# A change to a kernel

A Trainium2 kernel in Tile. Each change is traced through the code before it is run; then its result is given, and at the end why.

## The inputs

From the reference program:

~~~python
kernel_name = 'mk_sandwich_d2_jaxref_r4_773f9b'
~~~

The reference program's inputs, by name, type and shape:

~~~text
L0_attn_hidden_states: float32 [4, 512, 512]
L0_attn_in_proj_w: float32 [1024, 512]
L0_attn_gate_proj_w: float32 [1024, 512]
L0_attn_out_proj_w: float32 [512, 1024]
L0_attn_conv_weight: float32 [1024, 4]
L0_attn_conv_bias: float32 [1024]
L0_attn_dt_w: float32 [16, 64]
L0_attn_dt_b: float32 [16]
L0_attn_A_log: float32 [16, 64]
L0_attn_B: float32 [16, 64]
L0_attn_C: float32 [16, 64]
L0_attn_D: float32 [16, 64]
L0_ffn_gate_weight: float32 [8, 512]
L0_ffn_gate_up_weights: float32 [8, 704, 512]
L0_ffn_down_weights: float32 [8, 512, 352]
L0_ffn_shared_gate_up: float32 [1408, 512]
L0_ffn_shared_down: float32 [512, 704]
L1_attn_Wq: float32 [512, 2048]
L1_attn_Wk: float32 [512, 2048]
L1_attn_Wv: float32 [512, 2048]
L1_attn_Wa: float32 [512, 16]
L1_attn_ba: float32 [16]
L1_attn_Wb: float32 [512, 16]
L1_attn_bb: float32 [16]
L1_attn_Wg: float32 [512, 2048]
L1_attn_Wo: float32 [2048, 512]
L1_attn_qcw: float32 [2048, 4]
L1_attn_qcb: float32 [2048]
L1_attn_kcw: float32 [2048, 4]
L1_attn_kcb: float32 [2048]
L1_attn_vcw: float32 [2048, 4]
L1_attn_vcb: float32 [2048]
L1_attn_ln_w: float32 [128]
L1_attn_ln_b: float32 [128]
L1_ffn_switch_w: float32 [8, 262144]
L1_ffn_switch_b: float32 [8]
L1_ffn_w1: float32 [8, 32, 32]
L1_ffn_b1: float32 [8, 32]
L1_ffn_w2: float32 [8, 32, 32]
L1_ffn_b2: float32 [8, 32]
L1_ffn_w3: float32 [512, 512]
L1_ffn_b3: float32 [512]
~~~

## The kernel

This version passes the check below.

~~~python
from contextlib import ExitStack
import numpy as np
import concourse.bass as bass
import concourse.tile as tile
from concourse import mybir
from concourse._compat import with_exitstack
F32 = mybir.dt.float32
AF = mybir.ActivationFunctionType
ALU = mybir.AluOpType
AX = mybir.AxisListType
P = 128
B, S, D = 4, 512, 512
NT = B * S // P
TPB = S // P
KD = D // P
EPS = 1e-5
CI, H1 = 1024, 16
NCT = CI // P
E, F, NX = 8, 352, 10
FCH = [(0, 128), (128, 128), (256, 96)]
H2, CP = 16, P + 1
NPAIR = H2 // 2
LEVELS = [2, 4, 8, 16, 32, 64]
E2, HD = 8, 32
def _constants():
    i = np.arange(P)
    eye = np.eye(P)
    parts = {"ident": eye, "neg": -eye}
    row, col = i[:, None], i[None, :]
    parts["first"] = (col % 2 == 1) & (row == col - 1)
    parts["levels"] = np.concatenate(
        [((row // s) % 2 == 1) & (col // s == row // s - 1) for s in LEVELS], axis=1
    )
    dpad = np.zeros((P, TPB, CP))
    dpad[i, :, i + 1] = 1.0
    parts["dpad"] = dpad.reshape(P, -1)
    parts["block"] = row // HD == col // HD
    parts["ones"] = np.ones((P, P))
    parts["key"] = np.broadcast_to(E - np.arange(E), (P, E))
    pad1 = np.zeros((P, TPB, CP))
    pad1[:, :, 0] = 1.0
    parts["pad1"] = pad1.reshape(P, -1)
    at, n = {}, 0
    for name, a in parts.items():
        at[name] = (n, n + a.shape[1])
        n += a.shape[1]
    sel = np.zeros((H1, NCT, P))
    for ct in range(NCT):
        for half in range(2):
            sel[2 * ct + half, ct, half * 64 : (half + 1) * 64] = 1.0
    packed = np.concatenate([np.asarray(a, np.float32) for a in parts.values()], axis=1)
    return packed, at, sel.reshape(H1, -1).astype(np.float32)
CONST, AT, SEL = _constants()
@with_exitstack
def network(ctx: ExitStack, tc: tile.TileContext, a: dict, out: bass.AP, last: int = 4):
    nc = tc.nc
    glob = ctx.enter_context(tc.tile_pool(name="glob", bufs=1))
    small = ctx.enter_context(tc.tile_pool(name="small", bufs=4))
    psum = ctx.enter_context(tc.tile_pool(name="psum", bufs=1, space=bass.MemoryType.PSUM))
    dram = ctx.enter_context(tc.tile_pool(name="dram", bufs=2, space=bass.MemoryType.DRAM))
    def ps(tag, shape=(P, 512)):
        return psum.tile(list(shape), F32, tag=tag, name=tag, bufs={"mm": 3, "tr": 3, "sq": 2}[tag])
    x_in = a["x"].rearrange("(i p) d -> i p d", p=P)
    x = [glob.tile([P, D], F32, tag=f"x{i}", name=f"x{i}") for i in range(NT)]
    for i in range(TPB):
        nc.sync.dma_start(x[i], x_in[i])
    const = glob.tile([P, CONST.shape[1]], F32, tag="const", name="const")
    nc.scalar.dma_start(const, a["const"])
    for i in range(TPB, NT):
        nc.sync.dma_start(x[i], x_in[i])
    def c(name):
        lo, hi = AT[name]
        return const[:, lo:hi]
    ident, ones = c("ident"), c("ones")
    mhalf = glob.tile([P, 1], F32, tag="mhalf", name="mhalf")
    nc.gpsimd.memset(mhalf, -0.5)
    def stats(srcs, eps, tag):
        n = len(srcs)
        mv = small.tile([P, n, 2], F32, tag=f"mv{tag}", name="mv")
        for j, src in enumerate(srcs):
            st = small.tile([P, 6], F32, tag="st", name="st")
            nc.vector.bn_stats(st, src)
            nc.vector.bn_aggr(mv[:, j, :], st)
        rs = small.tile([P, n], F32, tag=f"rs{tag}", name="rs")
        nc.gpsimd.tensor_scalar(rs, mv[:, :, 1], eps, None, ALU.add)
        nc.gpsimd.tensor_tensor(rs, rs, mhalf.to_broadcast([P, n]), ALU.pow)
        return mv, rs
    def normalise(dst, src, mv, rs, j):
        nc.vector.tensor_scalar(
            dst, src, mv[:, j, 0:1], rs[:, j : j + 1], ALU.subtract, ALU.mult
        )
    def transposed(dst, src, i):
        tp = ps("tr")
        for k in range(KD):
            nc.tensor.transpose(tp[:, k * P : (k + 1) * P], src[:, k * P : (k + 1) * P], ident)
        nc.scalar.copy(dst[:, :, i * P : (i + 1) * P], tp.rearrange("p (k t) -> p k t", k=KD))
    def norm_transposed(pool, dst, b):
        tiles = [x[b * TPB + i] for i in range(TPB)]
        mv, rs = stats(tiles, EPS, "x")
        for i in range(TPB):
            xn = pool.tile([P, D], F32, tag="xn", name="xn", bufs=2)
            normalise(xn, tiles[i], mv, rs, i)
            transposed(dst, xn, i)
    def residual(pool, i, y):
        mv, rs = stats([y], EPS, "r")
        yn = pool.tile([P, D], F32, tag="xn", name="yn", bufs=2)
        normalise(yn, y, mv, rs, 0)
        nc.gpsimd.tensor_tensor(x[i], x[i], yn, ALU.add)
    def project(dst, w, xT, n=KD):
        for k in range(n):
            nc.tensor.matmul(dst, lhsT=w(k), rhs=xT[:, k, :], start=k == 0, stop=k == n - 1)
    def conv_silu(pool, dst, p, w, bias):
        cv = pool.tile([P, S], F32, tag="cv", name="cv", bufs=2)
        nc.scalar.activation(cv, p, AF.Identity, bias=bias, scale=w[:, 3:4])
        for j in range(1, 4):
            nc.vector.scalar_tensor_tensor(
                cv[:, j:], p[:, : S - j], w[:, 3 - j : 4 - j], cv[:, j:], ALU.mult, ALU.add
            )
        sg = pool.tile([P, S], F32, tag="sg", name="sg", bufs=2)
        nc.scalar.activation(sg, cv, AF.Sigmoid)
        nc.gpsimd.tensor_tensor(dst, cv, sg, ALU.mult)
    def top2(pool, logits, g):
        def t(tag, shape):
            return pool.tile(shape, F32, tag=tag, name=tag, bufs=1)
        def bc(v):
            return v.unsqueeze(2).to_broadcast([P, g, E])
        key = c("key").unsqueeze(1).to_broadcast([P, g, E])
        m = t("t2m", [P, g])
        nc.vector.tensor_reduce(m, logits, AX.X, ALU.max)
        e = t("t2e", [P, g, E])
        nc.vector.tensor_tensor(e, logits, bc(m), ALU.subtract)
        nc.scalar.activation(e, e, AF.Exp)
        ri = t("t2r", [P, g])
        nc.vector.tensor_reduce(ri, e, AX.X, ALU.add)
        nc.vector.reciprocal(ri, ri)
        hots, cur = [], e
        for k in range(2):
            mk = t(f"t2mk{k}", [P, g])
            nc.vector.tensor_reduce(mk, cur, AX.X, ALU.max)
            kk = t(f"t2kk{k}", [P, g, E])
            nc.vector.tensor_tensor(kk, cur, bc(mk), ALU.is_equal)
            nc.vector.tensor_tensor(kk, kk, key, ALU.mult)
            km = t(f"t2km{k}", [P, g])
            nc.vector.tensor_reduce(km, kk, AX.X, ALU.max)
            hot = t(f"t2h{k}", [P, g, E])
            nc.vector.tensor_tensor(hot, kk, bc(km), ALU.is_equal)
            hots.append(hot)
            if k == 0:
                cur = t("t2c", [P, g, E])
                nc.vector.scalar_tensor_tensor(cur, hot, -2.0, e, ALU.mult, ALU.add)
        return e, ri, hots
    def state_space():
        with tc.tile_pool(name="w1", bufs=1) as wp, tc.tile_pool(name="s1", bufs=2) as sp:
            prm = wp.tile([P, a["p1"].shape[1]], F32, tag="prm", name="prm")
            nc.scalar.dma_start(prm, a["p1"])
            sel = wp.tile([H1, NCT * P], F32, tag="sel", name="sel")
            nc.scalar.dma_start(sel, a["sel"])
            w_in = wp.tile([P, KD, CI], F32, tag="w_in", name="w_in")
            w_gate = wp.tile([P, KD, CI], F32, tag="w_gate", name="w_gate")
            w_out = wp.tile([P, NCT, D], F32, tag="w_out", name="w_out")
            for w, name in ((w_in, "w_in"), (w_gate, "w_gate")):
                src = a[name].rearrange("(k p) c -> p k c", p=P)
                for k in range(KD):
                    nc.scalar.dma_start(w[:, k, :], src[:, k, :])
            src = a["w_out"].rearrange("(k p) d -> p k d", p=P)
            for k in range(0, NCT, 2):
                nc.scalar.dma_start(w_out[:, k : k + 2, :], src[:, k : k + 2, :])
            cw = prm[:, 0:32].rearrange("p (c k) -> p c k", k=4)
            cb, al, Bc, Cc, Dc = (prm[:, 32 + 8 * j : 40 + 8 * j] for j in range(5))
            dtw = prm[:, 72:200].rearrange("p (c h) -> p c h", h=H1)
            dtb = prm[:H1, 200:201]
            A = wp.tile([P, NCT], F32, tag="A", name="A")
            nc.scalar.activation(A, al, AF.Exp)
            nc.vector.tensor_scalar(A, A, -1.0, None, ALU.mult)
            for b in range(B):
                xT = sp.tile([P, KD, S], F32, tag="xT", name="xT")
                norm_transposed(sp, xT, b)
                X = []
                for ct in range(NCT):
                    p = ps("mm")
                    project(p, lambda k: w_in[:, k, ct * P : (ct + 1) * P], xT)
                    xc = sp.tile([P, S], F32, tag="X", name="X", bufs=12)
                    conv_silu(sp, xc, p, cw[:, ct, :], cb[:, ct : ct + 1])
                    X.append(xc)
                zp = ps("sq")[:H1, :]
                for ct in range(NCT):
                    nc.tensor.matmul(
                        zp, lhsT=dtw[:, ct, :], rhs=X[ct], start=ct == 0, stop=ct == NCT - 1
                    )
                dt = softplus(sp, zp, dtb)
                G = []
                for ct in range(NCT):
                    p = ps("mm")
                    project(p, lambda k: w_gate[:, k, ct * P : (ct + 1) * P], xT)
                    g = sp.tile([P, S], F32, tag="G", name="G", bufs=10)
                    nc.scalar.activation(g, p, AF.Sigmoid)
                    G.append(g)
                for ct in range(NCT):
                    one = slice(ct, ct + 1)
                    dp = ps("tr")
                    nc.tensor.matmul(
                        dp, lhsT=sel[:, ct * P : (ct + 1) * P], rhs=dt, start=True, stop=True
                    )
                    da = sp.tile([P, S], F32, tag="da", name="da")
                    nc.scalar.activation(da, dp, AF.Exp, scale=A[:, one])
                    u = sp.tile([P, S], F32, tag="u", name="u")
                    nc.vector.scalar_tensor_tensor(u, dp, Bc[:, one], X[ct], ALU.mult, ALU.mult)
                    st = sp.tile([P, S], F32, tag="state", name="state")
                    nc.vector.tensor_tensor_scan(st, da, u, 0.0, ALU.mult, ALU.add)
                    dx = sp.tile([P, S], F32, tag="dx", name="dx")
                    nc.scalar.activation(dx, X[ct], AF.Identity, scale=Dc[:, one])
                    nc.vector.scalar_tensor_tensor(dx, st, Cc[:, one], dx, ALU.mult, ALU.add)
                    nc.gpsimd.tensor_tensor(G[ct], dx, G[ct], ALU.mult)
                for i in range(TPB):
                    po = ps("sq")
                    for ct in range(NCT):
                        nc.tensor.matmul(
                            po,
                            lhsT=G[ct][:, i * P : (i + 1) * P],
                            rhs=w_out[:, ct, :],
                            start=ct == 0,
                            stop=ct == NCT - 1,
                        )
                    residual(sp, b * TPB + i, po)
    def softplus(pool, zp, bias):
        def t(tag):
            return pool.tile([H1, S], F32, tag=tag, name=tag, bufs=1)
        z, w, s, q, r = t("sz"), t("sw"), t("ss"), t("sq_"), t("sr")
        nc.vector.tensor_scalar(z, zp, bias, None, ALU.add)
        nc.scalar.activation(w, zp, AF.Abs, bias=bias)
        nc.scalar.activation(w, w, AF.Exp, scale=-1.0)
        nc.vector.tensor_scalar(s, w, 2.0, None, ALU.add)
        nc.vector.reciprocal(s, s)
        nc.vector.tensor_tensor(s, s, w, ALU.mult)
        nc.vector.tensor_tensor(q, s, s, ALU.mult)
        nc.vector.tensor_scalar(r, q, 1.0 / 17.0, None, ALU.mult)
        for n in (15, 13, 11, 9, 7, 5, 3):
            nc.vector.scalar_tensor_tensor(r, r, 1.0 / n, q, ALU.add, ALU.mult)
        nc.vector.scalar_tensor_tensor(r, r, 1.0, s, ALU.add, ALU.mult)
        nc.vector.tensor_scalar(z, z, 0.0, 0.5, ALU.max, ALU.mult)
        nc.vector.tensor_tensor(r, r, z, ALU.add)
        dt = pool.tile([H1, S], F32, tag="dt", name="dt", bufs=2)
        nc.vector.tensor_scalar(dt, r, 2.0, None, ALU.mult)
        return dt
    def experts():
        with tc.tile_pool(name="w2", bufs=2) as wp, tc.tile_pool(name="s2", bufs=1) as sp:
            wr = sp.tile([P, KD, E], F32, tag="wr", name="wr")
            nc.scalar.dma_start(wr, a["wr"].rearrange("p (k e) -> p k e", k=KD))
            def weights(j):
                gu = wp.tile([P, KD, 2 * F], F32, tag="gu", name="gu")
                src = a["gu"][j].rearrange("(k p) f -> p k f", p=P)
                for k in range(0, KD, 2):
                    nc.sync.dma_start(gu[:, k : k + 2, :], src[:, k : k + 2, :])
                dn = wp.tile([P, len(FCH), D], F32, tag="dn", name="dn")
                for f, (lo, n) in enumerate(FCH):
                    nc.sync.dma_start(dn[:n, f, :], a["dn"][j, lo : lo + n, :])
                return gu, dn
            xT = [sp.tile([P, KD, S], F32, tag=f"xT{b}", name=f"xT{b}") for b in range(B)]
            y = [sp.tile([P, D], F32, tag=f"y{i}", name=f"y{i}") for i in range(NT)]
            for b in range(B):
                norm_transposed(sp, xT[b], b)
            lg = ps("sq")[:, : NT * E]
            for i in range(NT):
                for k in range(KD):
                    nc.tensor.matmul(
                        lg[:, i * E : (i + 1) * E],
                        lhsT=xT[i // TPB][:, k, (i % TPB) * P : (i % TPB + 1) * P],
                        rhs=wr[:, k, :],
                        start=k == 0,
                        stop=k == KD - 1,
                    )
            e, ri, hots = top2(sp, lg.rearrange("p (i e) -> p i e", e=E), NT)
            comb = sp.tile([P, NT, E], F32, tag="comb", name="comb")
            nc.vector.tensor_tensor(comb, hots[0], hots[1], ALU.add)
            nc.vector.tensor_tensor(comb, comb, e, ALU.mult)
            nc.vector.tensor_tensor(
                comb, comb, ri.unsqueeze(2).to_broadcast([P, NT, E]), ALU.mult
            )
            for j in range(NX):
                gu, dn = weights(j)
                for b in range(B):
                    act = sp.tile([P, len(FCH), S], F32, tag="act", name="act", bufs=2)
                    for f, (lo, n) in enumerate(FCH):
                        pg, pu = ps("mm"), ps("mm")
                        project(pg[:n], lambda k: gu[:, k, lo : lo + n], xT[b])
                        project(pu[:n], lambda k: gu[:, k, F + lo : F + lo + n], xT[b])
                        sl = sp.tile([P, S], F32, tag="sl", name="sl", bufs=3)
                        nc.scalar.activation(sl[:n], pg[:n], AF.Silu)
                        nc.vector.tensor_tensor(act[:n, f, :], sl[:n], pu[:n], ALU.mult)
                    for t in range(TPB):
                        i = b * TPB + t
                        pd = ps("tr")
                        for f, (lo, n) in enumerate(FCH):
                            nc.tensor.matmul(
                                pd,
                                lhsT=act[:n, f, t * P : (t + 1) * P],
                                rhs=dn[:n, f, :],
                                start=f == 0,
                                stop=f == len(FCH) - 1,
                            )
                        if j == 0:
                            nc.scalar.copy(y[i], pd)
                        elif j == 1:
                            nc.vector.tensor_tensor(y[i], y[i], pd, ALU.add)
                        else:
                            nc.vector.scalar_tensor_tensor(
                                y[i], pd, comb[:, i, j - 2 : j - 1], y[i], ALU.mult, ALU.add
                            )
                        if j == NX - 1:
                            residual(sp, i, y[i])
    def delta_rule():
        with (
            tc.tile_pool(name="w3", bufs=2) as wp,
            tc.tile_pool(name="b3", bufs=1) as bp,
            tc.tile_pool(name="s3", bufs=2) as sp,
            tc.tile_pool(name="r3", bufs=4) as rp,
        ):
            prm = bp.tile([P, a["p3"].shape[1]], F32, tag="prm3", name="prm3")
            nc.scalar.dma_start(prm, a["p3"])
            cw = prm[:, 0:192].rearrange("p (j h k) -> p j h k", j=3, k=4)
            cb = prm[:, 192:240].rearrange("p (j h) -> p j h", j=3)
            lnw, lnb = prm[:, 240:241], prm[:, 241:242]
            wab = prm[:, 242 : 242 + KD * 32].rearrange("p (k h) -> p k h", k=KD)
            ba, bb = prm[:H2, 370:371], prm[:1, 371:387]
            def chunk(v):
                return v.rearrange("p (c t) -> p c t", c=TPB)
            def one(v, cc):
                return v[:, cc * P : (cc + 1) * P]
            def every(v):
                return v.unsqueeze(1).to_broadcast([P, TPB, P])
            def decays(xT):
                zp = ps("sq")[:H2, :]
                project(zp, lambda k: wab[:, k, 0:H2], xT)
                al = bp.tile([H2, TPB, CP], F32, tag="al", name="al")
                nc.gpsimd.memset(al[:, :, 0:1], 0.0)
                nc.scalar.activation(al[:, :, 1:], chunk(zp), AF.Sigmoid, bias=ba)
                ga = bp.tile([H2, TPB * CP], F32, tag="ga", name="ga")
                flat = al.rearrange("h c t -> h (c t)")
                nc.vector.tensor_tensor_scan(ga, flat, c("pad1")[:H2], 0.0, ALU.mult, ALU.add)
                dd = dram.tile([2, H2, TPB * CP], F32, tag="dd", name="dd")
                nc.sync.dma_start(dd[0], flat)
                nc.sync.dma_start(dd[1], ga)
                bps = ps("sq")[:, : TPB * H2]
                for i in range(TPB):
                    dst = bps[:, i * H2 : (i + 1) * H2]
                    for k in range(KD):
                        nc.tensor.matmul(
                            dst,
                            lhsT=xT[:, k, i * P : (i + 1) * P],
                            rhs=wab[:, k, H2:],
                            start=k == 0,
                            stop=False,
                        )
                    nc.tensor.matmul(dst, lhsT=ones[:1, :], rhs=bb, start=False, stop=True)
                nb = bp.tile([P, TPB, H2], F32, tag="nb", name="nb", bufs=2)
                nc.scalar.activation(
                    nb, bps.rearrange("p (i h) -> p i h", h=H2), AF.Sigmoid
                )
                nc.vector.tensor_scalar(nb, nb, -1.0 / P, None, ALU.mult)
                return dd, nb
            def prepare(h, w, xT, dd, nb):
                ag = sp.tile([P, 2, TPB * CP], F32, tag="ag", name="ag")
                nc.sync.dma_start(ag, dd[:, h, :].unsqueeze(0).to_broadcast([P, 2, TPB * CP]))
                al, g = ag[:, 0, :], ag[:, 1, :].rearrange("p (c t) -> p c t", c=TPB)
                qk = sp.tile([P, 2, S], F32, tag="qk", name="qk")
                vT = rp.tile([P, S], F32, tag="vT", name="vT")
                for j, dst in ((1, qk[:, 0, :]), (0, qk[:, 1, :]), (2, vT)):
                    p = ps("mm")
                    project(p, lambda k: w[:, k, j, :], xT)
                    conv_silu(sp, dst, p, cw[:, j, h, :], cb[:, j, h : h + 1])
                kT, qT = qk[:, 0, :], qk[:, 1, :]
                d1 = sp.tile([P, TPB, CP], F32, tag="d1", name="d1", bufs=1)
                nc.gpsimd.tensor_tensor(
                    d1,
                    c("dpad").rearrange("p (c t) -> p c t", c=TPB),
                    nb[:, :, h : h + 1].to_broadcast([P, TPB, CP]),
                    ALU.mult,
                )
                m = sp.tile([P, TPB, CP], F32, tag="m", name="m")
                nc.vector.tensor_tensor_scan(
                    m.rearrange("p c t -> p (c t)"),
                    al,
                    d1.rearrange("p c t -> p (c t)"),
                    0.0,
                    ALU.mult,
                    ALU.add,
                )
                lt = sp.tile([P, TPB, P], F32, tag="lt", name="lt")
                pt = rp.tile([P, TPB, P], F32, tag="pt", name="pt")
                for dst, rhs, off in ((lt, kT, 0), (pt, qT, 1)):
                    p = ps("mm")
                    for cc in range(TPB):
                        nc.tensor.matmul(
                            one(p, cc), lhsT=one(kT, cc), rhs=one(rhs, cc), start=True, stop=True
                        )
                    nc.vector.tensor_tensor(dst, chunk(p), m[:, :, off : off + P], ALU.mult)
                kq = rp.tile([P, 2, TPB - 1, P], F32, tag="kq", name="kq")
                for j, v in enumerate((kT, qT)):
                    nc.gpsimd.tensor_tensor(
                        kq[:, j], chunk(v)[:, 1:, :], g[:, 1:, j : j + P], ALU.mult
                    )
                gc = rp.tile([P, TPB], F32, tag="gc", name="gc")
                nc.gpsimd.tensor_copy(gc, g[:, :, P])
                p = ps("tr")
                for cc in range(TPB - 1):
                    nc.tensor.transpose(one(p, cc), one(kT, cc), ident)
                kt = rp.tile([P, TPB - 1, P], F32, tag="kt", name="kt")
                nc.vector.tensor_tensor(
                    kt,
                    chunk(p)[:, : TPB - 1, :],
                    m[:, : TPB - 1, P:CP].to_broadcast([P, TPB - 1, P]),
                    ALU.mult,
                )
                yi = rp.tile([P, TPB, P], F32, tag="yi", name="yi")
                nc.gpsimd.tensor_tensor(yi, lt, every(c("first")), ALU.mult)
                nc.gpsimd.tensor_tensor(yi, yi, every(ident), ALU.add)
                return lt, yi, (vT, pt, kq, gc, kt, yi)
            def invert(both):
                def product(lhsT, rhs):
                    p = ps("tr")
                    for cc in range(TPB):
                        nc.tensor.matmul(
                            one(p, cc), lhsT=lhsT[:, cc, :], rhs=rhs[:, cc, :], start=True, stop=True
                        )
                    return chunk(p)
                for n in range(len(LEVELS)):
                    mask = every(one(c("levels"), n))
                    xs, vs = [], []
                    for lt, yi in both:
                        xi = sp.tile([P, TPB, P], F32, tag="xi", name="xi")
                        p = ps("tr")
                        for cc in range(TPB):
                            nc.tensor.transpose(one(p, cc), yi[:, cc, :], ident)
                        nc.scalar.copy(xi, chunk(p))
                        xs.append(xi)
                    for (lt, yi), xi in zip(both, xs):
                        vi = sp.tile([P, TPB, P], F32, tag="vi", name="vi")
                        nc.vector.tensor_tensor(vi, product(lt, xi), mask, ALU.mult)
                        vs.append(vi)
                    for (lt, yi), vi in zip(both, vs):
                        nc.vector.tensor_tensor(yi, yi, product(vi, yi), ALU.add)
            def recur(heads):
                o = sp.tile([P, TPB, 2, P], F32, tag="o", name="o")
                st = None
                for cc in range(TPB):
                    def pair(fill):
                        p = ps("sq")[:, : 2 * P].rearrange("p (j d) -> p j d", j=2)
                        for j in range(2):
                            terms = fill(j, *heads[j])
                            for n, (lhsT, rhs) in enumerate(terms):
                                nc.tensor.matmul(
                                    p[:, j, :],
                                    lhsT=lhsT,
                                    rhs=rhs,
                                    start=n == 0,
                                    stop=n == len(terms) - 1,
                                )
                        return p
                    def from_state(j, kq, which):
                        return [] if st is None else [(kq[:, which, cc - 1, :], st[:, j, :])]
                    r = sp.tile([P, 2, P], F32, tag="r", name="r")
                    nc.scalar.copy(
                        r,
                        pair(
                            lambda j, vT, pt, kq, gc, kt, yi: [
                                *from_state(j, kq, 0),
                                (one(vT, cc), c("neg")),
                            ]
                        ),
                    )
                    u = sp.tile([P, 2, P], F32, tag="u", name="u")
                    nc.vector.tensor_copy(
                        u, pair(lambda j, vT, pt, kq, gc, kt, yi: [(yi[:, cc, :], r[:, j, :])])
                    )
                    if cc < TPB - 1:
                        p = pair(lambda j, vT, pt, kq, gc, kt, yi: [(kt[:, cc, :], u[:, j, :])])
                        new = sp.tile([P, 2, P], F32, tag="S", name="S")
                        if st is None:
                            nc.vector.tensor_copy(new, p)
                        else:
                            for j in range(2):
                                nc.vector.scalar_tensor_tensor(
                                    new[:, j, :],
                                    st[:, j, :],
                                    heads[j][3][:, cc : cc + 1],
                                    p[:, j, :],
                                    ALU.mult,
                                    ALU.add,
                                )
                    nc.scalar.copy(
                        o[:, cc],
                        pair(
                            lambda j, vT, pt, kq, gc, kt, yi: [
                                *from_state(j, kq, 1),
                                (pt[:, cc, :], u[:, j, :]),
                            ]
                        ),
                    )
                    st = new
                return o
            def finish(o, pair, ws, wos, xT, y):
                rows = [(cc, j) for cc in range(TPB) for j in range(2)]
                mv, rs = stats([o[:, cc, j, :] for cc, j in rows], EPS / P, "o")
                for n, (cc, j) in enumerate(rows):
                    normalise(o[:, cc, j, :], o[:, cc, j, :], mv, rs, n)
                gated = []
                for j in range(2):
                    p = ps("mm")
                    project(p, lambda k: ws[j][:, k, 3, :], xT)
                    gt = sp.tile([P, S], F32, tag="gt", name="gt", bufs=1)
                    nc.scalar.activation(gt, p, AF.Sigmoid)
                    p = ps("tr")
                    for cc in range(TPB):
                        nc.tensor.transpose(one(p, cc), o[:, cc, j, :], ident)
                    oT = sp.tile([P, S], F32, tag="oT", name="oT", bufs=3)
                    nc.scalar.activation(oT, p, AF.Identity, bias=lnb, scale=lnw)
                    nc.gpsimd.tensor_tensor(oT, oT, gt, ALU.mult)
                    gated.append(oT)
                for i in range(TPB):
                    p = ps("mm")
                    for j in range(2):
                        nc.tensor.matmul(
                            p, lhsT=one(gated[j], i), rhs=wos[j], start=j == 0, stop=j == 1
                        )
                    if pair == 0:
                        nc.scalar.copy(y[i], p)
                    else:
                        nc.vector.tensor_tensor(y[i], y[i], p, ALU.add)
            for b in range(B):
                xT = bp.tile([P, KD, S], F32, tag="xT3", name="xT3")
                norm_transposed(bp, xT, b)
                dd, nb = decays(xT)
                y = [bp.tile([P, D], F32, tag=f"y3{i}", name=f"y3{i}") for i in range(TPB)]
                for pair in range(NPAIR):
                    ws, wos, heads = [], [], []
                    for j in range(2):
                        h = 2 * pair + j
                        w = wp.tile([P, KD, 4, P], F32, tag="wh", name="wh", bufs=3)
                        nc.sync.dma_start(
                            w.rearrange("p k j d -> p k (j d)"),
                            a["wh"][h].rearrange("(k p) c -> p k c", p=P),
                        )
                        wo = wp.tile([P, D], F32, tag="wo", name="wo", bufs=3)
                        nc.sync.dma_start(wo, a["wo"][h * P : (h + 1) * P, :])
                        ws.append(w)
                        wos.append(wo)
                        heads.append(prepare(h, w, xT, dd, nb))
                    invert([head[:2] for head in heads])
                    finish(recur([head[2] for head in heads]), pair, ws, wos, xT, y)
                for i in range(TPB):
                    residual(bp, b * TPB + i, y[i])
    def sequence_experts():
        with (
            tc.tile_pool(name="w4", bufs=1) as wp,
            tc.tile_pool(name="s4", bufs=2) as sp,
        ):
            w12 = wp.tile([P, 2, E2, HD], F32, tag="w12", name="w12")
            nc.scalar.dma_start(w12, a["w12"].rearrange("p (j e f) -> p j e f", j=2, e=E2))
            b12 = wp.tile([P, 2, E2], F32, tag="b12", name="b12")
            nc.scalar.dma_start(b12, a["b12"].rearrange("p (j e) -> p j e", j=2))
            w_o = wp.tile([P, KD, D], F32, tag="w4o", name="w4o")
            nc.scalar.dma_start(w_o, a["w4"].rearrange("(k p) d -> p k d", p=P))
            rows = wp.tile([1, B * E2 + D], F32, tag="rows", name="rows")
            nc.scalar.dma_start(rows, a["rows"])
            z = [wp.tile([P, TPB, D], F32, tag=f"z{b}", name=f"z{b}") for b in range(B)]
            zT = [wp.tile([P, KD, S], F32, tag=f"zT{b}", name=f"zT{b}") for b in range(B)]
            for b in range(B):
                tiles = [x[b * TPB + i] for i in range(TPB)]
                mv, rs = stats(tiles, EPS, "x")
                for i in range(TPB):
                    normalise(z[b][:, i, :], tiles[i], mv, rs, i)
                    transposed(zT[b], z[b][:, i, :], i)
            part = wp.tile([P, B, E2], F32, tag="part", name="part")
            for e in range(E2):
                sw = sp.tile([P, TPB, D], F32, tag="sw", name="sw", bufs=3)
                nc.sync.dma_start(sw, a["sw"][e].rearrange("(i p d) -> p i d", p=P, d=D))
                for b in range(B):
                    prod = sp.tile([P, TPB * D], F32, tag="prod", name="prod", bufs=1)
                    nc.vector.scalar_tensor_tensor(
                        prod,
                        z[b].rearrange("p i d -> p (i d)"),
                        1.0,
                        sw.rearrange("p i d -> p (i d)"),
                        ALU.mult,
                        ALU.mult,
                        accum_out=part[:, b, e : e + 1],
                    )
            n = B * E2
            lg = ps("sq")[:, :n]
            nc.tensor.matmul(
                lg, lhsT=ones, rhs=part.rearrange("p b e -> p (b e)"), start=True, stop=False
            )
            nc.tensor.matmul(lg, lhsT=ones[:1, :], rhs=rows[:, :n], start=False, stop=True)
            ex, ri, hots = top2(sp, lg.rearrange("p (b e) -> p b e", e=E2), B)
            hot = wp.tile([P, B, 2, E2], F32, tag="hot", name="hot")
            gate = wp.tile([P, B, 2], F32, tag="gate", name="gate")
            for k in range(2):
                nc.vector.tensor_copy(hot[:, :, k, :], hots[k])
                tmp = wp.tile([P, B, E2], F32, tag="gtmp", name="gtmp")
                nc.vector.tensor_tensor(tmp, hots[k], ex, ALU.mult)
                nc.vector.tensor_reduce(gate[:, :, k], tmp, AX.X, ALU.add)
                nc.vector.tensor_tensor(gate[:, :, k], gate[:, :, k], ri, ALU.mult)
            hot8 = hot.rearrange("p b k e -> p (b k) e")
            gate8 = gate.rearrange("p b k -> p (b k)")
            G = 2 * B
            wblk, bias = [], []
            for j in range(2):
                acc = wp.tile([P, G, HD], F32, tag=f"wacc{j}", name="wacc")
                for e in range(E2):
                    pick = hot8[:, :, e : e + 1].to_broadcast([P, G, HD])
                    src = w12[:, j, e, :].unsqueeze(1).to_broadcast([P, G, HD])
                    if e == 0:
                        nc.vector.tensor_tensor(acc, src, pick, ALU.mult)
                    else:
                        term = wp.tile([P, G, HD], F32, tag="wterm", name="wterm", bufs=2)
                        nc.gpsimd.tensor_tensor(term, src, pick, ALU.mult)
                        nc.vector.tensor_tensor(acc, acc, term, ALU.add)
                if j == 1:
                    nc.vector.tensor_tensor(
                        acc, acc, gate8.unsqueeze(2).to_broadcast([P, G, HD]), ALU.mult
                    )
                blk = wp.tile([P, G, P], F32, tag=f"wblk{j}", name="wblk")
                block = c("block").rearrange("p (n f) -> p n f", f=HD)
                for g in range(G):
                    nc.vector.tensor_tensor(
                        blk[:, g, :].rearrange("p (n f) -> p n f", f=HD),
                        block,
                        acc[:, g, :].unsqueeze(1).to_broadcast([P, P // HD, HD]),
                        ALU.mult,
                    )
                tmp = wp.tile([P, G, E2], F32, tag="btmp", name="btmp")
                nc.vector.tensor_tensor(
                    tmp, hot8, b12[:, j, :].unsqueeze(1).to_broadcast([P, G, E2]), ALU.mult
                )
                bs = wp.tile([P, G], F32, tag=f"bias{j}", name="bias")
                nc.vector.tensor_reduce(bs, tmp, AX.X, ALU.add)
                wblk.append(blk)
                bias.append(bs)
            nc.vector.tensor_tensor(bias[1], bias[1], gate8, ALU.mult)
            b2 = wp.tile([P, B], F32, tag="b2", name="b2")
            nc.vector.tensor_reduce(
                b2, bias[1].rearrange("p (b k) -> p b k", k=2), AX.X, ALU.add
            )
            for b in range(B):
                ot = sp.tile([P, KD, S], F32, tag="ot", name="ot")
                for ct in range(KD):
                    po = ps("tr")
                    for k in range(2):
                        g = 2 * b + k
                        ph = ps("mm")
                        nc.tensor.matmul(
                            ph, lhsT=wblk[0][:, g, :], rhs=zT[b][:, ct, :], start=True, stop=True
                        )
                        hh = sp.tile([P, S], F32, tag="hh", name="hh", bufs=3)
                        nc.scalar.activation(hh, ph, AF.Gelu, bias=bias[0][:, g : g + 1])
                        nc.tensor.matmul(
                            po, lhsT=wblk[1][:, g, :], rhs=hh, start=k == 0, stop=k == 1
                        )
                    nc.vector.scalar_tensor_tensor(
                        ot[:, ct, :], po, b2[:, b : b + 1], zT[b][:, ct, :], ALU.add, ALU.add
                    )
                for i in range(TPB):
                    p = ps("sq")
                    for k in range(KD):
                        nc.tensor.matmul(
                            p,
                            lhsT=ot[:, k, i * P : (i + 1) * P],
                            rhs=w_o[:, k, :],
                            start=k == 0,
                            stop=False,
                        )
                    nc.tensor.matmul(p, lhsT=ones[:1, :], rhs=rows[:, n:], start=False, stop=True)
                    residual(sp, b * TPB + i, p)
    for block in (state_space, experts, delta_rule, sequence_experts)[:last]:
        block()
    out_v = out.rearrange("(i p) d -> i p d", p=P)
    for i in range(NT):
        nc.sync.dma_start(out_v[i], x[i])
def _by_channel(v, n):
    return v.reshape(n, P, -1).transpose(1, 0, 2).reshape(P, -1)
def _arrays(t):
    f = np.float32
    p1 = np.zeros((P, 201), f)
    p1[:, 0:32] = _by_channel(t["L0_attn_conv_weight"], NCT)
    for j, name in enumerate(("conv_bias", "A_log", "B", "C", "D")):
        p1[:, 32 + 8 * j : 40 + 8 * j] = _by_channel(t[f"L0_attn_{name}"].reshape(CI), NCT)
    dtw = t["L0_attn_dt_w"].reshape(CI)
    for ct in range(NCT):
        for half in range(2):
            r = slice(half * 64, half * 64 + 64)
            p1[r, 72 + ct * H1 + 2 * ct + half] = dtw[ct * P + half * 64 :][:64]
    p1[:H1, 200] = t["L0_attn_dt_b"]
    shared = t["L0_ffn_shared_gate_up"].T
    gu = np.empty((NX, D, 2 * F), f)
    dn = np.empty((NX, F, D), f)
    for j in range(2):
        gu[j, :, :F] = shared[:, j * F : (j + 1) * F]
        gu[j, :, F:] = shared[:, 2 * F + j * F : 2 * F + (j + 1) * F]
        dn[j] = t["L0_ffn_shared_down"].T[j * F : (j + 1) * F]
    gu[2:] = t["L0_ffn_gate_up_weights"].transpose(0, 2, 1)
    dn[2:] = t["L0_ffn_down_weights"].transpose(0, 2, 1)
    p3 = np.zeros((P, 387), f)
    for j, n in enumerate("qkv"):
        p3[:, 64 * j : 64 * j + 64] = _by_channel(t[f"L1_attn_{n}cw"], H2)
        p3[:, 192 + 16 * j : 208 + 16 * j] = _by_channel(t[f"L1_attn_{n}cb"], H2)
    p3[:, 240], p3[:, 241] = t["L1_attn_ln_w"], t["L1_attn_ln_b"]
    p3[:, 242:370] = _by_channel(
        np.concatenate([t["L1_attn_Wa"], t["L1_attn_Wb"]], axis=1), KD
    )
    p3[:H2, 370] = t["L1_attn_ba"]
    p3[0, 371:387] = t["L1_attn_bb"]
    wh = np.stack([t[f"L1_attn_W{n}"].reshape(D, H2, P) for n in "qkvg"], axis=2)
    w12 = np.stack([t["L1_ffn_w1"].transpose(2, 0, 1), t["L1_ffn_w2"].transpose(2, 0, 1)], axis=1)
    b12 = np.stack([t["L1_ffn_b1"].T, t["L1_ffn_b2"].T], axis=1)
    rows = np.concatenate([np.tile(t["L1_ffn_switch_b"], B), t["L1_ffn_b3"]])[None, :]
    arrays = {
        "x": t["L0_attn_hidden_states"].reshape(B * S, D),
        "const": CONST,
        "sel": SEL,
        "p1": p1,
        "w_in": t["L0_attn_in_proj_w"].T,
        "w_gate": t["L0_attn_gate_proj_w"].T,
        "w_out": t["L0_attn_out_proj_w"].T,
        "wr": _by_channel(t["L0_ffn_gate_weight"].T, KD),
        "gu": gu,
        "dn": dn,
        "p3": p3,
        "wh": wh.transpose(1, 0, 2, 3).reshape(H2, D, 4 * P),
        "wo": t["L1_attn_Wo"],
        "sw": t["L1_ffn_switch_w"],
        "w12": np.tile(w12.reshape(HD, -1), (P // HD, 1)),
        "b12": np.tile(b12.reshape(HD, -1), (P // HD, 1)),
        "w4": t["L1_ffn_w3"].T,
        "rows": rows,
    }
    return {k: np.ascontiguousarray(v) for k, v in arrays.items()}
def kernel(last=4, **inputs):
    import concourse.bacc as bacc
    from concourse.bass_utils import run_bass_kernel_spmd
    arrays = _arrays({k: np.asarray(v) for k, v in inputs.items()})
    nc = bacc.Bacc("TRN2", target_bir_lowering=False, num_devices=1)
    aps = {
        k: nc.dram_tensor(f"in_{k}", v.shape, mybir.dt.from_np(v.dtype), kind="ExternalInput").ap()
        for k, v in arrays.items()
    }
    out = nc.dram_tensor("out", (B * S, D), F32, kind="ExternalOutput").ap()
    with tile.TileContext(nc) as tc:
        network(tc, aps, out, last)
    r = run_bass_kernel_spmd(nc, [{f"in_{k}": v for k, v in arrays.items()}], core_ids=[0])
    return r.results[0]["out"].reshape(B, S, D)
~~~

## The check

Each version is built for the chip and then run in the instruction-level simulator with its race detector on. The run must end, and the outputs must be finite and agree with the reference within bounds. A version can fail by a data race, a semaphore race, a deadlock, NaN or inf, wrong values, a read of memory that it has not written, or a refusal by the build. The simulator fills memory that was never written with NaN and refuses most reads of bytes that still belong to an earlier tile. Tile gives a tile its slot at its first write; tiles of one tag take their slots in the order in which the code first writes them, while other ready work may be reordered; a deadlock over slots is found when the kernel is built.

## Change 1, to the kernel above

~~~diff
--- before.py
+++ after.py
@@ -439,8 +439,8 @@
                         vs.append(vi)
                     for (lt, yi), vi in zip(both, vs):
                         nc.vector.tensor_tensor(yi, yi, product(vi, yi), ALU.add)
-            def recur(heads):
-                o = sp.tile([P, TPB, 2, P], F32, tag="o", name="o")
+                    yield
+            def recur(heads, o):
                 st = None
                 for cc in range(TPB):
                     def pair(fill):
@@ -497,7 +497,7 @@
                         ),
                     )
                     st = new
-                return o
+                    yield
             def finish(o, pair, ws, wos, xT, y):
                 rows = [(cc, j) for cc in range(TPB) for j in range(2)]
                 mv, rs = stats([o[:, cc, j, :] for cc, j in rows], EPS / P, "o")
@@ -506,7 +506,7 @@
                 gated = []
                 for j in range(2):
                     p = ps("mm")
-                    project(p, lambda k: ws[j][:, k, 3, :], xT)
+                    project(p, lambda k: ws[j][:, k, :], xT)
                     gt = sp.tile([P, S], F32, tag="gt", name="gt", bufs=1)
                     nc.scalar.activation(gt, p, AF.Sigmoid)
                     p = ps("tr")
@@ -526,27 +526,43 @@
                         nc.scalar.copy(y[i], p)
                     else:
                         nc.vector.tensor_tensor(y[i], y[i], p, ALU.add)
+            def in_turns(*parts):
+                parts = list(parts)
+                while parts:
+                    parts = [p for p in parts if next(p, parts) is not parts]
+            before = None
             for b in range(B):
                 xT = bp.tile([P, KD, S], F32, tag="xT3", name="xT3")
                 norm_transposed(bp, xT, b)
                 dd, nb = decays(xT)
                 y = [bp.tile([P, D], F32, tag=f"y3{i}", name=f"y3{i}") for i in range(TPB)]
-                for pair in range(NPAIR):
-                    ws, wos, heads = [], [], []
-                    for j in range(2):
-                        h = 2 * pair + j
-                        w = wp.tile([P, KD, 4, P], F32, tag="wh", name="wh", bufs=3)
-                        nc.sync.dma_start(
-                            w.rearrange("p k j d -> p k (j d)"),
-                            a["wh"][h].rearrange("(k p) c -> p k c", p=P),
-                        )
-                        wo = wp.tile([P, D], F32, tag="wo", name="wo", bufs=3)
-                        nc.sync.dma_start(wo, a["wo"][h * P : (h + 1) * P, :])
-                        ws.append(w)
-                        wos.append(wo)
-                        heads.append(prepare(h, w, xT, dd, nb))
-                    invert([head[:2] for head in heads])
-                    finish(recur([head[2] for head in heads]), pair, ws, wos, xT, y)
+                for pair in range(NPAIR + 1):
+                    now, parts = None, []
+                    if pair < NPAIR:
+                        ws, wos, heads = [], [], []
+                        for j in range(2):
+                            h = 2 * pair + j
+                            w = wp.tile([P, KD, 3, P], F32, tag="wh", name="wh")
+                            nc.sync.dma_start(
+                                w.rearrange("p k j d -> p k (j d)"),
+                                a["wh"][h].rearrange("(k p) c -> p k c", p=P),
+                            )
+                            wg = wp.tile([P, KD, P], F32, tag="wg", name="wg", bufs=4)
+                            nc.sync.dma_start(wg, a["wg"][h].rearrange("(k p) c -> p k c", p=P))
+                            wo = wp.tile([P, D], F32, tag="wo", name="wo", bufs=4)
+                            nc.sync.dma_start(wo, a["wo"][h * P : (h + 1) * P, :])
+                            ws.append(wg)
+                            wos.append(wo)
+                            heads.append(prepare(h, w, xT, dd, nb))
+                        now = ([head[2] for head in heads], pair, ws, wos, xT, y)
+                        parts.append(invert([head[:2] for head in heads]))
+                    if before:
+                        o = sp.tile([P, TPB, 2, P], F32, tag="o", name="o")
+                        parts.append(recur(before[0], o))
+                    in_turns(*parts)
+                    if before:
+                        finish(o, *before[1:])
+                    before = now
                 for i in range(TPB):
                     residual(bp, b * TPB + i, y[i])
     def sequence_experts():
@@ -709,7 +725,7 @@
     )
     p3[:H2, 370] = t["L1_attn_ba"]
     p3[0, 371:387] = t["L1_attn_bb"]
-    wh = np.stack([t[f"L1_attn_W{n}"].reshape(D, H2, P) for n in "qkvg"], axis=2)
+    wh = np.stack([t[f"L1_attn_W{n}"].reshape(D, H2, P) for n in "qkv"], axis=2)
     w12 = np.stack([t["L1_ffn_w1"].transpose(2, 0, 1), t["L1_ffn_w2"].transpose(2, 0, 1)], axis=1)
     b12 = np.stack([t["L1_ffn_b1"].T, t["L1_ffn_b2"].T], axis=1)
     rows = np.concatenate([np.tile(t["L1_ffn_switch_b"], B), t["L1_ffn_b3"]])[None, :]
@@ -725,7 +741,8 @@
         "gu": gu,
         "dn": dn,
         "p3": p3,
-        "wh": wh.transpose(1, 0, 2, 3).reshape(H2, D, 4 * P),
+        "wh": wh.transpose(1, 0, 2, 3).reshape(H2, D, 3 * P),
+        "wg": t["L1_attn_Wg"].reshape(D, H2, P).transpose(1, 0, 2),
         "wo": t["L1_attn_Wo"],
         "sw": t["L1_ffn_switch_w"],
         "w12": np.tile(w12.reshape(HD, -1), (P // HD, 1)),
~~~

### Trace

1. The hunks, in order.
 - `invert` gains a `yield` at the end of each level, and `recur` now takes `o` instead of allocating it. Tags in play are `xi`, `vi`, `yi`, and PSUM tag `tr`.
 - `recur` yields after `st = new` instead of returning `o`. Tags are `r`, `u`, `S`, `o`, and PSUM tag `sq`.
 - `finish` reads the gate weight as `ws[j][:, k, :]`.
 - A driver `in_turns` and a carried `before` are added. The pair loop has `NPAIR + 1` trips. `wh` is now `[P, KD, 3, P]` with the pool's 2 slots, a new tag `wg` has 4 slots, and `wo` goes from 3 slots to 4.
 - On the host, `wh` stacks only "qkv".
 - On the host, `wh` is reshaped to `3 * P` columns and an array `wg` is added.

2. Yield placement in `invert`. The `yield` sits at the depth of `for (lt, yi), vi in zip(both, vs)`, inside `for n in range(len(LEVELS))` and outside `product`. `invert` is therefore a generator with six yields that emits nothing until it is advanced. Is every level emitted? The driver decides that, in step 4.

3. Yield placement in `recur`. It is in the `for cc` body after `st = new`, so there are four yields. `st`, `new` and `cc` live in the generator's own frame. The lambdas and `from_state` are called at once by `pair(...)`, before the yield, so no closure reads a later `cc`. At `cc = 3`, `new` keeps the tile of `cc = 2`, and `st` is not used again. Closed.

4. The driver: `parts = [p for p in parts if next(p, parts) is not parts]`. While the comprehension runs, `parts` still names the old list, because the rebinding comes after. A yield gives `None`, which is not the list, so the generator stays. Exhaustion returns the default, the same list object, so the generator goes. With both present, rounds 1 to 4 emit invert level n and recur chunk n. Round 5 emits level 4 and drops `recur`, round 6 emits level 5, and round 7 drops `invert`. All six levels and all four chunks are emitted. At pair 0 only `invert` runs. At pair 8 only `recur` runs.

5. The carry. `now` is `(heads, pair, ws, wos, xT, y)`, and `finish(o, *before[1:])` gives `finish(o, pair, ws, wos, xT, y)`, which matches the signature. At pair 0, `before` is `None`: initially, and again for b = 1, since trip 8 leaves `now = None`. Trip 1 finishes pair 0, trip 4 finishes pair 3, and trip 8 finishes pair 7, all before `residual(bp, b * TPB + i, y[i])`. The pair number passed is the old one, so `if pair == 0` makes the `nc.scalar.copy(y[i], p)` the first write of each `y` tile, and the later pairs add. Every pair is counted once.

6. Does `xT3` or `y3` (one slot each) get overwritten under a delayed reader? Trip 8 emits `finish` of pair 7, the last gate projection from `xT`, before batch b + 1 calls `norm_transposed`. The residuals are also emitted before the new `y` writes. `dd` and `nb` are read only in `prepare`, all before the next `decays`. Closed.

7. The `r3` slots: `vT`, `pt`, `kq`, `gc`, `kt`, `yi`, four each, two per pair. Pair 0 takes slots 0 and 1, and pair 1 takes 2 and 3 in trip 1 while pair 0 is live. The same trip emits `recur` of pair 0, the last reader. Pair 2 in trip 2 needs slots 0 and 1, whose readers all come earlier in the code. In trip 5, pair 5 reuses the slots of pair 3, which was consumed in trip 4. No tile waits for a release written after it. For batch 1, pair 0 reuses the slots of pair 6 of batch 0, consumed in trip 7. Closed.

8. `lt` has two slots in `s3` and is read by `product(lt, xi)`. Trip p emits all levels of `invert` for pair p before trip p + 1 calls `prepare`, so two slots suffice. `qk`, `m` and `ag` are used only inside `prepare`. `recur` of the old pair reads only the tuple `(vT, pt, kq, gc, kt, yi)`, none of it in `s3`. This is the point where a delayed `recur` could have held a slot that the next `prepare` needs, and the tuple's membership closes it.

9. Weights. `w` is read only by `project(p, lambda k: w[:, k, j, :], xT)` in `prepare`, with j in 1, 0, 2. Two slots are enough, and index 3 is no longer used. `wg` and `wo` must survive one trip: in trip p two belong to pair p and two to pair p - 1, four in all. Pair p's tiles displace those of pair p - 2, whose `finish` was emitted in trip p - 1. The sync queue then waits on work already issued on earlier trips. No cycle.

10. Interleaved temporary tags. `xi` and `vi` have two slots, with two live per level, and belong to `invert` alone. `r`, `u` and `S` belong to `recur` alone. `S` at `cc = 2` displaces that of `cc = 0`, whose last readers are the `cc = 1` update and the `cc = 1` output matmuls, already emitted. `o` is first written inside the first chunk, and it is finished before the next `o` is created. The interleaving makes no new sharing.

11. PSUM. The `tr` tag is used by `invert`, the `sq` tag by `recur`. The tags stay at 3 + 3 + 2 = 8 one-bank tiles. Each product or `pair` tile is evacuated at once, and no tile is open at a yield. Could the `start` of one stream clear another's bits? The Trainium skill's PSUM page says `first_mm` clears the whole bank over the written quadrants. Here the two streams hold different banks, and within one `sq` bank the group j = 0 ends before j = 1 starts in code. The j = 0 data stays, because only bits are cleared. The matmuls write PSUM in issue order by the same page. Closed.

12. Does `yi` reach `recur` fully inverted? Pair p's last level writes `nc.vector.tensor_tensor(yi, yi, product(vi, yi), ALU.add)` in trip p. `recur` of pair p starts in trip p + 1 and reads `yi[:, cc, :]`, a tracked read after that write. The interleaved recur uses the other pair's `yi`. Values are unchanged.

13. Host arrays. Stacking gives `(D, H2, 3, P)`, and the transpose and reshape give `(H2, D, 384)`, which matches the destination `p k (j d)` of 384 columns. `wg` is `(H2, D, P)`. `a["wg"][h]` is `(512, 128)`, rearranged to `[128, 4, 128]`, equal to the tile. The DRAM inputs are declared from the dictionary, so `in_wg` exists. Row k * 128 + p of head h is the slice formerly at j = 3. The gate lhsT `ws[j][:, k, :]` is `[128, 128]`, f32 in SBUF, legal for TensorE.

14. Space in `w3`. Before: 3 * 8192 + 3 * 2048 = 30720 bytes per partition. After: 2 * 6144 + 4 * 2048 + 4 * 2048 = 28672. This is 2048 less, and the other pools do not change.

15. Weighing. No fault was met in slots, banks, shapes or values. The riskiest access is `recur` reading the previous pair's `yi`, `kq` and `pt` while `prepare` has already written a new pair. It is closed by `tc.tile_pool(name="r3", bufs=4)` with two tiles per pair, and by `recur` running before the third pair's `prepare`. The forecast is a pass.

Verdict before the run: it passes the check (chance of passing: 94 in 100).

### Result

The version passed the check.

## Why change 1 passed

A near version deadlocked:

~~~text
DeadlockException: Deadlock detected!
Tile wh_5354 (needed by I-5355, InstDMACopy from kernel.py::546) is waiting for a slot of tag 'wh' (without tag= or offset=, a tile's tag is its name) of pool 'w3' (bufs=3); all of that tag's slots are held by wh_4877, wh_4956, wh_5275.
Tile wo_5356 (needed by I-5357, InstDMACopy from kernel.py::551) is waiting for a slot of tag 'wo' (without tag= or offset=, a tile's tag is its name) of pool 'w3' (bufs=3); all of that tag's slots are held by wo_4879, wo_4958, wo_5277.
[cut]
~~~

From that version to this one:

~~~diff
--- before.py
+++ after.py
@@ -507,5 +507,5 @@
                 for j in range(2):
                     p = ps("mm")
-                    project(p, lambda k: ws[j][:, k, 3, :], xT)
+                    project(p, lambda k: ws[j][:, k, :], xT)
                     gt = sp.tile([P, S], F32, tag="gt", name="gt", bufs=1)
                     nc.scalar.activation(gt, p, AF.Sigmoid)
@@ -543,12 +543,14 @@
                         for j in range(2):
                             h = 2 * pair + j
-                            w = wp.tile([P, KD, 4, P], F32, tag="wh", name="wh", bufs=3)
+                            w = wp.tile([P, KD, 3, P], F32, tag="wh", name="wh")
                             nc.sync.dma_start(
                                 w.rearrange("p k j d -> p k (j d)"),
                                 a["wh"][h].rearrange("(k p) c -> p k c", p=P),
                             )
-                            wo = wp.tile([P, D], F32, tag="wo", name="wo", bufs=3)
+                            wg = wp.tile([P, KD, P], F32, tag="wg", name="wg", bufs=4)
+                            nc.sync.dma_start(wg, a["wg"][h].rearrange("(k p) c -> p k c", p=P))
+                            wo = wp.tile([P, D], F32, tag="wo", name="wo", bufs=4)
                             nc.sync.dma_start(wo, a["wo"][h * P : (h + 1) * P, :])
-                            ws.append(w)
+                            ws.append(wg)
                             wos.append(wo)
                             heads.append(prepare(h, w, xT, dd, nb))
@@ -724,5 +726,5 @@
     p3[:H2, 370] = t["L1_attn_ba"]
     p3[0, 371:387] = t["L1_attn_bb"]
-    wh = np.stack([t[f"L1_attn_W{n}"].reshape(D, H2, P) for n in "qkvg"], axis=2)
+    wh = np.stack([t[f"L1_attn_W{n}"].reshape(D, H2, P) for n in "qkv"], axis=2)
     w12 = np.stack([t["L1_ffn_w1"].transpose(2, 0, 1), t["L1_ffn_w2"].transpose(2, 0, 1)], axis=1)
     b12 = np.stack([t["L1_ffn_b1"].T, t["L1_ffn_b2"].T], axis=1)
@@ -740,5 +742,6 @@
         "dn": dn,
         "p3": p3,
-        "wh": wh.transpose(1, 0, 2, 3).reshape(H2, D, 4 * P),
+        "wh": wh.transpose(1, 0, 2, 3).reshape(H2, D, 3 * P),
+        "wg": t["L1_attn_Wg"].reshape(D, H2, P).transpose(1, 0, 2),
         "wo": t["L1_attn_Wo"],
         "sw": t["L1_ffn_switch_w"],
~~~

The most fragile place is the weight lifetime. `finish` of a pair now runs one trip later, so its gate weights and `wo` stay live while the next pair's `prepare` calls run. Two tiles per pair over two pairs make four, and `wg = wp.tile([P, KD, P], F32, tag="wg", name="wg", bufs=4)` together with `bufs=4` on `wo` holds them. The q, k and v part is read only in `prepare`, so `wh` is free again early and two slots serve it.

The near version kept the gate columns inside `wh` and read `ws[j][:, k, 3, :]` in the delayed `finish`, with `bufs=3`. Its message shows `wh_5354` waiting while `wh_4877`, `wh_4956` and `wh_5275` hold every slot. Likely these are pair 0's two tiles and pair 1's first, with pair 1's second waiting. `wo_5356` stands the same way.

The release needs `finish` of pair 0, which is written after that `prepare`. Both take tiles of PSUM tag `mm`, whose first writes follow code order, so `finish` likely cannot go ahead of it. The message is cut and does not name that edge. The code-order rule is given with the check; the slot count comes from code and message.

On a chip. No chip run of this version is shown, and a pass in the simulator leaves that open.

The trace in hindsight. The forecast was right. Step 9 decided it: `wh` is read only in `prepare`, and `wg` and `wo` need two tiles for pair p and two for pair p - 1, four in all. Those are the lines on which the near version deadlocked, although step 15 ranked the `r3` tiles as riskier; these had four slots in the passing kernel already.

Recounted and found to hold: six and four yields in steps 2 and 3 and the rounds in step 4, slot reuse in step 7, and 30720 to 28672 bytes in step 14. The pass settles the slot doubts in steps 7 to 10 for the build, and the values in steps 4, 5, 12 and 13 for the simulator.

To carry over. When a software pipeline in Tile delays a consumer by one trip, count for each tag it reads the tiles created from the consumer's own tiles on until that consumer is emitted, and compare with `bufs`. Splitting off the part of a tile that only the late consumer reads lets the rest be released early.
